# A change to a kernel

A Trainium2 kernel in raw Bass. Each change is traced through the code before it is run; then its result is given, and at the end why.

## The inputs

The reference program's inputs, by name, type and shape:

~~~text
x: float32 [8, 256, 256]
ctx_2048: float32 [8, 77, 512]
mask_BxS2_ik0: int32 [8, 77]
g_xattn: float32 [2]
g_ffn: float32 [2]
L0_xattn_b: float32 [1]
L0_ffn_gate_w: float32 [64, 256]
L0_ffn_gate_bias: float32 [64]
L0_ffn_Wg: float32 [64, 176, 256]
L0_ffn_Wu: float32 [64, 176, 256]
L0_ffn_Wd: float32 [64, 256, 176]
L0_ffn_Sg: float32 [352, 256]
L0_ffn_Su: float32 [352, 256]
L0_ffn_Sd: float32 [256, 352]
L1_xattn_w_qkv: float32 [768, 256]
L1_xattn_w_proj: float32 [256, 256]
L1_xattn_b_proj: float32 [256]
L1_ffn_norm_w: float32 [256]
L1_ffn_w1: float32 [1024, 256]
L1_ffn_w3: float32 [1024, 256]
L1_ffn_w2: float32 [256, 1024]
L1_ffn_gate_w: float32 [8, 256]
L1_ffn_a1: float32 [8, 16, 256]
L1_ffn_b1: float32 [8, 1024, 16]
L1_ffn_a3: float32 [8, 16, 256]
L1_ffn_b3: float32 [8, 1024, 16]
L1_ffn_a2: float32 [8, 16, 1024]
L1_ffn_b2: float32 [8, 256, 16]
~~~

## The kernel

This version passes the check below. Parts that the changes do not touch are left out, as marked.

~~~python
from contextlib import ExitStack
import concourse.bass as bass
from concourse import mybir
F32 = mybir.dt.float32
F32R = mybir.dt.float32r
BF16 = mybir.dt.bfloat16
FP16 = mybir.dt.float16
I32 = mybir.dt.int32
ALU = mybir.AluOpType
ACT = mybir.ActivationFunctionType
AX = mybir.AxisListType.X
P = 128
BATCH, SEQ, D = 8, 256, 256
# ... lines 14 to 16 left out
DC = D // P
NKEY = 77
# ... lines 19 to 24 left out
NPAR = P // (2 * DH1)
# ... lines 26 to 30 left out
NK1 = NKEY + SEQ
NKP = NK1 + NK1 % 2
# ... lines 33 to 58 left out
class Chain:
    def __init__(self, eng, sem):
        self.eng, self.sem, self.base, self.k = eng, sem, 0, 0
    def at(self, base):
# ... lines 63 to 71 left out
def after(eng, sem, count):
    if not (isinstance(count, int) and count <= 0):
        eng.wait_ge(sem, count)
def bass_flamingo(nc, A, out):
    with ExitStack() as ctx:
# ... lines 77 to 165 left out
        with ExitStack() as region:
            s = tensors(region)
            wqkv = s("wqkv", [P, DC, 3 * D])
            kqS = s("kqS", [P, DC, NPAR, SEQ])
            klow = s("klow", [P, 1])
            kraw = s("kraw", [P, HP1, NKEY])
            ktmp = s("ktmp", [P, HP1, NKEY])
# ... lines 173 to 175 left out
            kM = s("kM", [P, 2, HP1, NKP], F32R)
            wproj = s("wproj", [P, NG1, D])
            bproj = s("bproj", [P, D])
            qP = s("qP", [P, HP1, 2, SEQ], F32R)
            v1 = s("v1", [P, 2, 3, H1, DH1])
            nmx = s("nmx", [P, TB * H1])
            pD = s("pD", [P, AHEAD, NK1])
# ... lines 183 to 217 left out
        with ExitStack() as region:
            s = tensors(region)
            kA = s("kA", [P, BATCH * DC, HC0 * NKEY])
            vA = s("vA", [NKEY, BATCH, H0, DH0 + 1])
            maskI = s("maskI", [P, BATCH * NKEY], I32)
            bias0 = s("bias0", [P, BATCH, NKEY])
            bvec = s("bvec", [P, 1])
            sA = s("sA", [P, 2, H0, NKEY])
            mxA = s("mxA", [P, 2, H0])
            pA = s("pA", [P, 2, H0, NKEY])
            pTA = s("pTA", [NKEY, H0, P])
# ... lines 229 to 295 left out
        d_s, d_mx, d_exp, d_pt, d_eva, d_evd, d_pv, d_au, d_rec, d_rx, d_den, d_att, d_pr, d_x = (
            sem(n) for n in ("d_s", "d_mx", "d_exp", "d_pt", "d_eva", "d_evd", "d_pv", "d_au", "d_rec", "d_rx", "d_den", "d_att", "d_pr", "d_x"))
        d_kst, d_kc = sem("d_kst"), sem("d_kc")
        d_kl = [sem(f"d_kl{c}") for c in range(DC)]
# ... lines 300 to 320 left out
        PLACES_AT, FILL_AT = 4, 6
        FILLED_AT = FILL_AT + NT // 2
        BLOCKS = 16
        def blocks(eng, body, extra=1, load=None):
            def one_pass(first, i, steps):
                if load:
                    load(first)
                for n in range(steps):
                    body(first + n, i, n)
            one_pass(0, 0, BLOCKS)
            with eng.Fori(1, NBLK // BLOCKS - 1) as i:
                one_pass(BLOCKS * i, i, BLOCKS)
            one_pass(NBLK - BLOCKS, NBLK // BLOCKS - 1, BLOCKS - (NBLK - NRUN) + extra)
        def turn(i, n, slots):
            return (BLOCKS // slots) * i + n // slots
        def table(eng, row, first, n, low, high):
            _, values = nc.values_load_multi_w_load_instructions(
                row[0:1, bass.ds(first, n)], engines=[eng.engine], min_val=low, max_val=high,
                skip_runtime_bounds_check_because="the tables are clamped to these bounds when they are made")
            return values
        EARLY_B, LATE_B = slice(0, NT - 4), slice(NT - 4, NT)
        EARLY_E, LATE_E = slice(0, NT - 2 * TB), slice(NT - 2 * TB, NT)
        def inside(j):
            return not isinstance(j, int) or 0 <= j < NRUN
        def stores_of(q):
            return (NRUN - q + YS - 1) // YS
        STEPS = TB * H1
        CK = 3
        UNIT_AT = ((1,), (3, 4), (7, 8), (11, 12))
        FIRST_UNIT_AT = ((10,), (12, 13), (16, 17), (20, 21))
# ... lines 351 to 358 stand in the diff
        def unit_bank(b, j):
            n = len(FIRST_BANKS) if isinstance(b, int) and b == 0 else 1
            return FIRST_BANKS[j % n], j - n
        def unit_needs(j):
            return -1 if j < U_K else U_K - 1
        VALUES_AFTER = 2
        SCORE_BANKS = (0, 1, 7)
        def score_bank(k):
            return SCORE_BANKS[k % AHEAD]
        def last_in_bank(k):
            return k - AHEAD if k >= AHEAD else max(n for n in range(STEPS) if n % AHEAD == k) - STEPS
        REC_AT, COPY_AT, DEN_AT, ATT_AT = 0, 3, 5, 6
        REDUCE_AT, SUMS_AT, VE_AT, RSTD_AT = (9, 11, 14, 16), (13, 18), 20, 28
        FIRST_REDUCE_AT, FIRST_SUMS_AT, FIRST_VE_AT = (11, 13, 16, 18), (15, 20), 22
        SECOND_REDUCE_AT, SECOND_SUMS_AT, SECOND_VE_AT, SECOND_RSTD_AT, SECOND_NORM_AT = (0, 1, 2, 3), (4, 4), 5, 8, 9
        PROJ_AT, RES_AT = ((6, 7), (9, 10)), (8, 11)
        E_VE_AT, E_POW_AT, E_RSTD_AT, E_NORM_AT = 12, 14, 18, (19, 20)
        E_TURN_AT, E_COPY_AT, E_LOGITS_AT, E_TAKE_AT = (22, 24), (23, 25), 26, 27
        E_SUMS = 2
        SELECT_AT = (1, 3, 4, 5, 6, 7, 9, 10, 12, 13, 14)
        HEAD_HIGH_AT, HEAD_HALF_AT, HEAD_TURN_AT, HEAD_RANKS_AT, HEAD_LOW_AT, HEAD_COPY_AT = 4, 19, 21, 23, 25, 27
        HEAD_BANK = 2
        E_VE, E_POW, E_NORMED, E_LOGITS, E_TAKEN, E_STEPS = 1, 2, (3, 4), 9, 10, 10
        SEL_LESS, SEL_EXP, SEL_DONE, SEL_STEPS = 1, 2, 3, 3
        def e_turned(b, r):
            return E_STEPS * b + (6 if last_batch(b) else 5 + 2 * r)
        def e_copied(b, r):
            return E_STEPS * b + (7 + r if last_batch(b) else 6 + 2 * r)
        LATE_TURN_AT, LATE_LOGITS_AT, LATE_EXP_AT = 1, 2, 5
        LATE_SELECT_AT = {4: (0,), 5: (1, 2, 3), 6: (4, 5, 6), 7: (7, 8, 9, 10)}
        def at_step(b, k):
            b, k = (b - 1, k + STEPS) if k < 0 else (b + 1, k - STEPS) if k >= STEPS else (b, k)
# ... lines 391 to 396 left out
        def to_come(b):
            return not isinstance(b, int) or b < BATCH
        def last_batch(b):
            return isinstance(b, int) and b + 1 == BATCH
# ... lines 401 to 420 left out
        def _(sp):
# ... lines 422 to 430 left out
            for h in range(HC0):
                sp.dma_start(kA[h * DH0:(h + 1) * DH0, :, h * NKEY:(h + 1) * NKEY],
                             A["kA"][h].rearrange("d (n k) -> d n k", k=NKEY)).then_inc(ld_k, 16)
# ... lines 434 to 499 left out
            def load_values(b):
                if b >= 2:
                    sp.wait_ge(d_pv, H1 * (b - 1))
                sp.dma_start(v1[0:NKEY, b % 2, 0, :, :], A["ctx"][b][:, D:2 * D].rearrange("k (h d) -> k h d", h=H1)).then_inc(d_cv[b % 2], 16)
            def store_kq(b, m):
                sp.wait_ge(d_ea, UNITS * b + RESTS[m] + 1)
                sp.wait_ge(d_el, len(RESTS) * b + m + 1)
                if b:
                    sp.wait_ge(d_kl[1], KQ_LOAD * (2 * b - 1 + m))
# ... lines 509 to 512 left out
            def load_kq(b, m, c):
                n = KQ_COPIES * b + DC * m + c
                if n < DC:
                    sp.wait_ge(d_zero, ZERO_PIECES)
                after(sp, d_kc, n - DC + 1)
                sp.wait_ge(d_kst, KQ_STORE * (2 * b + m + 1))
                for x, parts in enumerate((K_PARTS, Q_PARTS)[m]):
                    for part in parts:
                        for e in range(2):
                            at = e * P // 2 + part * DH1
                            sp.dma_start(kqS[at:at + DH1, c, :, :], kq_part(m, x, e)[:, c, :, :]).then_inc(d_kl[c], 16)
# ... lines 524 to 588 left out
        def _(pool):
# ... lines 590 to 614 left out
            power(0, slice(0, NT // XG))
            power(1, slice(NT // XG, NT))
# ... lines 617 to 624 left out
            def s_sum(t, r):
                pool.wait_ge(s_y, t + 1)
                pool.wait_ge(b_n, NT)
                rows = x[:, bass.ds(t, 1), :].rearrange("p t d -> p (t d)")
                pool.tensor_tensor(rows, rows, yC[:, r, :], ALU.add).then_inc(s_add, 1)
# ... lines 630 to 704 left out
            own.at(own.k)
            own.link(pool.memset(kM[:, :, :, NK1:NKP].bitcast(F32), 0.0))
# ... lines 707 to 710 left out
                pool.tensor_tensor(r0D[:, s, :], veD[:, s, :], half[:, 0:2 * TB].rearrange("p (s t) -> p s t", s=2)[:, s, :], ALU.pow).then_inc(pow_ready, 1)
            power_d(4, slice(0, 1))
            for n in range(FIRST_GATHERS, TB * TOPK):
                gather_row(1, 1, *divmod(n, TOPK))
            def split(k):
                pool.wait_ge(r_ld[k % 2], 16 * (k // 2 + 1))
                raw = wraw[:, k % 2, :]
                if 4 <= k < 8:
                    raw = raw.rearrange("p (c n) -> p c n", c=2)[:, :, 0:ER + D]
                high, low = (w13[x][:, k // DC, k % DC, :] if k < 4 else
                             aw2[x][:, 2 * (k - 4):2 * (k - 3), :] if k < 8 else b13[x][:, k - 8, :]
                             for x in range(2))
                own.link(pool.tensor_copy(high, raw))
                def part(ap, j):
                    return ap[:, j:j + 1, :] if 4 <= k < 8 else ap[:, j * RAW // 2:(j + 1) * RAW // 2]
                own.step(pool.tensor_tensor(part(low, 0), part(raw, 0), part(high, 0).bitcast(F32), ALU.subtract))
                pool.tensor_tensor(part(low, 1), part(raw, 1), part(high, 1).bitcast(F32), ALU.subtract).then_inc(r_done, 1)
            def e_power(b):
                pool.wait_ge(e_in, E_STEPS * b + E_VE)
                tiles = slice(TB * b, TB * (b + 1))
                pool.tensor_tensor(r0[:, tiles], ve[:, tiles], half[:, tiles], ALU.pow).then_inc(e_in, 1)
            def context(b, r):
                pool.wait_ge(d_ctx, 16 * b + 16)
                if not (isinstance(b, int) and b < 2):
                    pool.wait_ge(d_s, STEPS * (b - 1))
                    pool.sem_inc(pool_turn, 1)
                rows = kM[:, r, :, 0:NKEY]
                pool.tensor_copy(rows, kraw[:]).then_inc(d_ck, 1)
                pool.wait_ge(d_ck, CK * b + 1)
# ... lines 740 to 745 stand in the diff
                    rows = x[:, bass.ds(TB * b + r, 1), :].rearrange("p t d -> p (t d)")
                    pool.tensor_tensor(rows, rows, bproj[:], ALU.add).then_inc(d_bias, 1)
            def spread_rec(b, g):
                pool.wait_ge(d_rec, NG1 * b + g + 1)
                after(pool, d_den, NG1 * b + g)
                pool.sem_inc(pool_turn, 1)
                pool.tensor_copy(recX[:], rec[:, g, :, :].rearrange("p h t -> p t h").unsqueeze(3).broadcast_to([P, TB, HG1, P // HG1])).then_inc(d_rx, 1)
            GATHER_STEP = STEPS // (TB * TOPK)
            SUM_AFTER = (TB * HG1 - GATHER_STEP, TB * HG1 + GATHER_STEP)
            def sum_rows(b, r):
                t, q = TB * b + r, TB * (b % 2) + r
                pool.wait_ge(k_ld[q], 16 * TOPK * (b // 2 + 1))
                pool.wait_ge(k_red, 2 * t)
                own.step(pool.tensor_tensor(yg[:, q, 0:2, :], yg[:, q, 0:2, :], yg[:, q, 4:6, :], ALU.add))
                own.link(pool.tensor_tensor(yg[:, q, 2:4, :], yg[:, q, 2:4, :], yg[:, q, 6:8, :], ALU.add))
                own.link(pool.tensor_tensor(yg[:, q, 0:2, :], yg[:, q, 0:2, :], yg[:, q, 2:4, :], ALU.add))
                after(pool, k_used, t - 2 * TB + 1)
                pool.tensor_tensor(ysum[:, q, :], yg[:, q, 0, :], yg[:, q, 1, :], ALU.add).then_inc(k_red, 2)
            def pool_batch(b, s, i):
                if b == 0:
                    pool.wait_ge(k_red, 2 * TB)
                    for k in range(FIRST_GATHERS):
                        gather_row(2, 0, 0, k)
                    power_d(5, slice(1, 2))
                    for k in range(FIRST_GATHERS, TOPK):
                        gather_row(2, 0, 0, k)
                    spread_rec(0, 0)
                    for k in range(TOPK):
                        gather_row(2, 0, 1, k)
                if to_come(b + 1):
                    add_bias(b + 1)
                for g in range(NG1):
                    for n in range(TB * TOPK // NG1):
                        at = TB * HG1 * g + GATHER_STEP * n
                        if to_come(b + 3):
                            gather_in_turn(b + 3, g * TB * TOPK // NG1 + n, STEPS * b + at)
                        if at in SUM_AFTER and b and to_come(b + 2):
                            sum_rows(b + 2, SUM_AFTER.index(at))
                        if at == (FIRST_VE_AT if b == 0 else VE_AT) and to_come(b + 2):
# ... lines 785 to 790 stand in the diff
                        split(g)
                    if b == BATCH - 2 and g < NG1 - 1:
                        split(4 + 2 * g)
                        split(5 + 2 * g)
                    if last_batch(b) and g == 0:
                        f_rest_nT(0)
                        f_masks(0)
                    if last_batch(b) and g == NG1 - 2:
                        f_rest_lT(0)
                if to_come(b + 2):
                    context(b + 2, s)
                if b == BATCH - 2:
                    own.link(pool.memset(triE[:], 1.0))
                    pool.affine_select(out=triE[:], in_=triE[:], compare_op=ALU.is_gt, fill=0.0, base=0,
                                       pattern=[[1, E1], [-1, E1]], channel_multiplier=0).then_inc(const_ready, 1)
            def f_masks(b):
                pool.wait_ge(e_sel, SEL_DONE + SEL_STEPS * (TB * b >= EARLY_E.stop))
                after(pool, f_low, LOW_STEPS * b)
                tiles = slice(TB * b, TB * (b + 1))
                for kind in range(3):
                    pool.tensor_copy(maskS[:, kind, :, :].rearrange("p t (e r) -> p t e r", e=E1),
                                     selE[:, kind, tiles, :].unsqueeze(3).broadcast_to([P, TB, E1, R1]))
                pool.tensor_copy(maskS[:, 3, :, :], rho[:, tiles].unsqueeze(2).broadcast_to([P, TB, ER])).then_inc(f_low, 1)
            def f_rest_nT(b):
                pool.wait_ge(f_nT, NT_STEPS * b + NT_HIGH)
                after(pool, f_h, FC1 * (b - 1))
                pool.tensor_tensor(nTE[1][:, b % 2, :, :], nA[:, b % 2, :, :], nTE[0][:, b % 2, :, :].bitcast(F32), ALU.subtract).then_inc(f_nT, 1)
            def f_rest_lT(b):
                pool.wait_ge(f_low, LOW_STEPS * b + LOW_HIGH)
                after(pool, f_d, FC1 * (b - 1))
                pool.tensor_tensor(lT[1][:, b % 2, :, :, :], lF, lT[0][:, b % 2, :, :, :].bitcast(F32), ALU.subtract).then_inc(f_low, 1)
            pool.wait_ge(ld_d, 64)
# ... lines 823 to 828 stand in the diff
            e_power(BATCH - 1)
            for b in range(1, BATCH):
                f_rest_nT(b)
                f_masks(b)
                f_rest_lT(b)
        @block.scalar
        def _(act):
            act.wait_ge(ld_small, 64)
            act.activation(tg[:], gates[:], ACT.Tanh).then_inc(tanh_ready, 1)
            def a_copy_nT(t, r):
                act.wait_ge(a_t, t + 1)
                after(act, a_s, t - 1)
                act.copy(nT[:, r, :, :], ps[:, 0, 0:D].rearrange("p (c n) -> p c n", c=DC)).then_inc(a_nT, 1)
            def a_softmax(t, r):
                act.wait_ge(a_sub, t + 1)
                after(act, a_pt, t - 1)
                act.activation(pA[:, r, :, :], sA[:, r, :, :], ACT.Exp).then_inc(a_exp, 1)
            def a_copy_pT(t):
                act.wait_ge(a_pt, t + 1)
                after(act, a_o, t)
                for c in range(DC):
                    act.copy(pTA[:, c * HC0:(c + 1) * HC0, :],
                             ps[0:NKEY, 5 + c, :].rearrange("p (h n) -> p h n", h=HC0)).then_inc(a_pT, 1)
            def a_step(t, r, i):
                a_copy_pT(t)
                if not (isinstance(t, int) and t + 3 >= NT):
                    a_copy_nT(t + 3, 1 - r)
                if not (isinstance(t, int) and t + 2 >= NT):
                    a_softmax(t + 2, r)
            for t in range(3):
# ... lines 859 to 863 left out
            def b_copy_nT(t):
# ... lines 865 to 867 left out
                act.copy(nT[:, r, :, :], ps[:, 3 * r, 0:D].rearrange("p (c n) -> p c n", c=DC)).then_inc(b_nT, 1)
# ... lines 869 to 874 left out
            def s_copy_xT(t, r):
                act.wait_ge(s_tx, t + 1)
                after(act, s_gu, 2 * t - 2)
                act.copy(xT[:, r, :, :], ps[:, 0, 0:D].rearrange("p (c n) -> p c n", c=DC)).then_inc(s_xT, 1)
# ... lines 879 to 882 left out
            def s_copy_hT(t):
                act.wait_ge(s_th, t + 1)
                after(act, c_dn, t)
                act.copy(hT[:], ps[0:IC, 4, :].rearrange("p (f c n) -> p f c n", f=2, c=2)).then_inc(s_hT, 1)
            def s_step(t, r, i):
                first = isinstance(t, int) and t == 0
                for f in range(2):
# ... lines 890 to 892 left out
                    act.copy(us[:, f, :], ps[:, 2 + f, I0:GU]).then_inc(s_u, 1)
# ... lines 894 to 906 left out
            def c_copy_xT(b, n):
# ... lines 908 to 911 left out
                act.copy(xT[:, n % 2, :, :], ps[:, n % 2, 0:D].rearrange("p (c n) -> p c n", c=DC)).then_inc(c_xT, 1)
# ... lines 913 to 916 left out
                if inside(j):
                    act.wait_ge(c_gu, j + 1)
                    after(act, c_h, j - 1)
                    act.activation(sg[:, n % 2, :], ps[:, 2 + n % 2, 0:I0], ACT.Silu).then_inc(c_silu, 1)
                c_copy_xT(j + 1, n + 1)
                if inside(j - 1):
                    if isinstance(j, int) and j == 1:
                        act.wait_ge(s_add, NT)
                    act.wait_ge(c_dn, NT + j)
                    act.wait_ge(c_w, j)
                    if not (isinstance(j, int) and j <= YS):
                        act.wait_ge(c_st[(n - 1) % YS], 16 * turn(i, n - 1, YS))
                    act.activation(yC[:, (n - 1) % YS, :], ps[:, 6 + (n - 1) % 2, 0:D], ACT.Copy,
                                   scale=wS[:, (n - 1) % XS:(n - 1) % XS + 1]).then_inc(c_y, 1)
                if inside(j - 2):
                    store_y(j - 2, n - 2)
            c_copy_xT(0, 0)
            blocks(act, c_step, extra=2)
            def d_unit(b, r, j):
                act.wait_ge(d_p, UNITS * b + j + 1)
                if j in RESTS:
                    after(act, d_kst, 2 * KQ_STORE * b)
                bank, _ = unit_bank(b, j)
                two = ps[:, bank, :].rearrange("p (c n) -> p c n", c=DC)
                if j < U_K:
                    i = act.copy(nTD[:], two)
                elif j == U_K:
                    i = act.copy(kqh[:, 0, :, :], two)
                elif j == U_V:
                    i = act.copy(v1[:, r, 1:3, :, :], ps[:, bank, :].rearrange("p (t h d) -> p t h d", t=TB, h=H1))
# ... lines 947 to 964 stand in the diff
                act.activation(pD[:, k % AHEAD, :], ps[:, score_bank(k), 0:NK1], ACT.Exp, bias=nmx[:, k:k + 1],
                               accum_out=den[:, k // TB // HG1, k // TB % HG1, k % TB:k % TB + 1]).then_inc(d_exp, 1)
            def d_copy_pT(b, k):
                h, t = k // TB, k % TB
                act.wait_ge(d_pt, STEPS * b + k + 1)
                after(act, d_pv, H1 * b + h - 2 * HPV + 1)
                act.copy(pT[:, h % (2 * HPV), :, t * P:(t + 1) * P], ps[:, 5 + k % 2, 0:3 * P].rearrange("p (c n) -> p c n", c=3)).then_inc(d_eva, 1)
            def d_copy_group(b, g):
                act.wait_ge(d_pv, H1 * b + HG1 * (g + 1))
                after(act, d_att, NG1 * b + g - 1)
                act.copy(attU[:, g % 2, :], ps[:, 4, 0:SEQ]).then_inc(d_au, 1)
            def f_high_nT(b, r, i):
                act.wait_ge(f_ld[r], 16 * (i + 1))
                after(act, f_h, FC1 * (b - 1))
                act.copy(nTE[0][:, r, :, :], nA[:, r, :, :]).then_inc(f_nT, 1)
            def f_copy_masks(b, r):
                act.wait_ge(f_low, LOW_STEPS * b + LOW_TURNED)
                after(act, f_out, OUT_STEPS * (b - 1))
                act.copy(maskT[:, r, 0:2, :], ps[:, 6, :].rearrange("p (k n) -> p k n", k=2))
                act.copy(maskT[:, r, 2:4, :], ps[:, 7, :].rearrange("p (k n) -> p k n", k=2)).then_inc(f_low, 1)
            def f_high_lT(b, r):
                act.wait_ge(f_low, LOW_STEPS * b + LOW_CHOSEN)
                after(act, f_d, FC1 * (b - 1))
                act.copy(lT[0][:, r, :, :, :], lF).then_inc(f_low, 1)
            def f_copy_half():
                act.wait_ge(f_half, 1)
                act.wait_ge(d_ck, CK * BATCH)
                act.copy(maskT[:, 0, 0:2, :], ps[:, HEAD_BANK, :].rearrange("p (k n) -> p k n", k=2)).then_inc(f_half, 1)
            def f_copy_rest():
                act.wait_ge(f_low, LOW_TURNED)
                act.copy(maskT[:, 0, 2:4, :], ps[:, HEAD_BANK, :].rearrange("p (k n) -> p k n", k=2)).then_inc(f_low, 1)
            def e_exp(tiles, phase):
                act.wait_ge(e_sel, SEL_STEPS * phase + SEL_LESS)
                act.activation(pr[:, tiles, :], pr[:, tiles, :], ACT.Exp).then_inc(e_sel, 1)
            def f_head(k):
                if k == SELECT_AT[0]:
                    e_exp(EARLY_E, 0)
                if k == HEAD_HIGH_AT:
                    act.wait_ge(d_p, UNITS * BATCH)
                    act.wait_ge(d_el, len(RESTS) * BATCH)
                    act.wait_ge(d_kst, 2 * KQ_STORE * BATCH)
                    f_high_nT(0, 0, 0)
                if k == HEAD_HALF_AT + 1:
                    f_copy_half()
                if k == HEAD_TURN_AT + 1:
                    f_copy_rest()
                if k == HEAD_COPY_AT:
                    act.wait_ge(d_s, STEPS * (BATCH - 1))
                    f_high_lT(0, 0)
            def d_batch(b, r, i):
                for k in range(STEPS):
                    if n := at_step(b, k + AHEAD - 1):
                        d_softmax(*n)
                    if last_batch(b):
                        f_head(k)
# ... lines 1020 to 1038 stand in the diff
            d_copy_group(BATCH - 1, NG1 - 1)
            def f_silu(b, f, second):
                n = chunk(b, f)
                act.wait_ge(f_d if second else f_h, n + 1)
                after(act, f_g2 if second else f_g1, n)
                act.activation(sl[:, int(second), :], ps[:, f % 4, 0:SEQ], ACT.Silu).then_inc(f_s2 if second else f_s1, 1)
            def f_high_g(b, f):
                n = chunk(b, f)
                act.wait_ge(f_g1, n + 1)
                act.wait_ge(f_g2, n + 1)
                after(act, f_dn, n - 1)
                act.copy(gT[0][:, f % 2, :, :], gg[:, f % 2, :, :]).then_inc(f_gh, 1)
                act.wait_ge(f_gs, n + 1)
                act.copy(gsT[0][:, f % 2, :], gsum[:, f % 2, :]).then_inc(f_gsh, 1)
            def f_batch(b, r, i):
                for f in range(FC1):
                    if f == LATE_EXP_AT and isinstance(b, int) and b == 0:
                        e_exp(LATE_E, 1)
                    if f == PREP_AT + 1 and not last_batch(b):
                        f_copy_masks(b + 1, 1 - r)
                    f_silu(b, f, False)
                    if f == LOW_AT + 1 and not last_batch(b):
                        f_high_lT(b + 1, 1 - r)
                    if n := chunk_back(b, f, 1):
                        f_silu(*n, True)
                        f_high_g(*n)
                    if f == OUT_AT and not last_batch(b):
                        f_high_nT(b + 1, 1 - r, i + r)
            batches(act, f_batch)
            f_silu(BATCH - 1, FC1 - 1, True)
            f_high_g(BATCH - 1, FC1 - 1)
        @block.tensor
        def _(pe):
# ... lines 1072 to 1082 left out
            def a_scores(t, r, b):
                pe.wait_ge(a_nT, t + 1)
                after(pe, a_sub, t - 1)
                for c in range(DC):
                    last = mm(ps[:, 1 + 2 * r + c, 0:HC0 * NKEY], nT[:, r, c, :], kA[:, bass.ds(DC * b + c, 1), :], True, True)
                last.then_inc(a_s, 1)
            def a_step(t, r, i):
                pe.wait_ge(a_exp, t + 1)
                after(pe, a_pT, 2 * t)
                for h in range(H0):
                    last = pe.transpose(ps[0:NKEY, 5 + h // HC0, (h % HC0) * P:(h % HC0 + 1) * P], pA[:, r, h, :], ident[:])
# ... lines 1094 to 1136 left out
            def transpose_rows(slot, bank, at=0):
                for c in range(DC):
                    last = pe.transpose(ps[:, bank, at + c * P:at + (c + 1) * P], xg[:, slot, c * P:(c + 1) * P], ident[:])
                return last
            def transpose_h(slot, bank, at=0):
                for c in range(2):
                    last = pe.transpose(ps[0:IC, bank, at + c * P:at + (c + 1) * P], hC[:, slot, c * IC:(c + 1) * IC], ident[:])
# ... lines 1144 to 1272 left out
            def d_unit(b, j, parts=(0, 1)):
# ... lines 1274 to 1284 left out
                elif j in (U_K, U_Q):
                    at = D if j == U_K else 0
                    for g in parts:
                        for c in range(DC):
                            last = mm(ps[:, bank, g * SEQ:(g + 1) * SEQ], wqkv[:, c, at + g * P:at + (g + 1) * P], nTD[:, c, :], c == 0, c == DC - 1)
# ... lines 1290 to 1295 left out
            def d_scores(b, k, s):
                h, t = k // TB, k % TB
                if k % (STEPS // DC) == 0:
                    pe.wait_ge(d_kc, KQ_COPIES * (b + 1) - (k == 0))
                if k == 0:
                    pe.wait_ge(d_ck, CK * (b + 1))
                after(pe, d_exp, STEPS * b + last_in_bank(k) + 1)
                mm(ps[:, score_bank(k), 0:NKP], qP[:, h // 2, h % 2, t * P:(t + 1) * P], kM[:, s, h // 2, :], True, True).then_inc(d_s, 1)
            KEYS_AT = (0, NKEY, NKEY + P)
            def d_transpose(b, k):
                pe.wait_ge(d_exp, STEPS * b + k + 1)
                after(pe, d_eva if k % 2 else d_evd, H1 * b + k // 2)
                for c, at in enumerate(KEYS_AT):
                    last = pe.transpose(ps[:, 5 + k % 2, c * P:(c + 1) * P], pD[:, k % AHEAD, at:at + P], ident[:])
                last.then_inc(d_pt, 1)
            def d_values(b, h0, s, i):
# ... lines 1312 to 1318 left out
                for c, rows in enumerate((NKEY, P, P)):
                    for h in range(h0, h0 + HPV):
                        q = h % HG1
                        last = mm(ps[32 * q:32 * q + DH1, 4, 0:SEQ], v1[0:rows, s, c, h, :], pT[0:rows, h % (2 * HPV), c, :], c == 0, c == 2)
# ... lines 1323 to 1348 left out
            def e_logits(b, bank, at):
                pe.wait_ge(ld_e, 16 * 5)
                pe.wait_ge(e_in, e_copied(b, TB - 1))
                for r in range(TB):
                    for c in range(DC):
                        last = mm(ps[:, bank, at + r * E1:at + (r + 1) * E1], nTs[:, c, r * P:(r + 1) * P], ga13[:, c, 0:E1], c == 0, c == DC - 1)
                last.then_inc(e_in, 1)
            def head_masks(kind):
                for j in range(2):
                    for t in range(TB):
                        at = j * SEQ + t * P
                        last = pe.transpose(ps[:, HEAD_BANK, at:at + P], maskS[:, kind + j, t, :], ident[:])
# ... lines 1361 to 1387 left out
            def d_batch(b, s, i):
                for k in range(STEPS):
                    if n := at_step(b, k + AHEAD):
                        d_scores(*n, s if k + AHEAD < STEPS else 1 - s)
# ... lines 1392 to 1400 left out
                    for j, steps in enumerate(unit_at(b)):
                        if k in steps and not last_batch(b):
# ... lines 1403 to 1408 left out
                    if last_batch(b):
# ... lines 1410 to 1442 left out
            def f_masks(b):
# ... lines 1444 to 1446 left out
                for kind in range(4):
                    for t in range(TB):
                        at = (kind % 2) * SEQ + t * P
                        last = pe.transpose(ps[:, 6 + kind // 2, at:at + P], maskS[:, kind, t, :], ident[:])
# ... lines 1451 to 1493 left out
            def f_batch(b, r, i):
                for f in range(FC1):
# ... lines 1496 to 1507 left out
                    if f == PREP_AT and not last_batch(b):
                        f_masks(b + 1)
                    if f == LOW_AT and not last_batch(b):
# ... lines 1511 to 1517 left out
        def _(dve):
            own, sub, norms = Chain(dve, dve_own), Chain(dve, dve_sub), Chain(dve, dve_norms)
            total = [0]
            def begin():
                own.at(total[0])
            def end():
                total[0] += own.k
                own.at(total[0])
            def per_tile(t, n):
                own.at(total[0] + n * t)
# ... lines 1528 to 1552 left out
            def first_stats(g0, g1, phase):
                tiles = slice(g0 * NT // XG, g1 * NT // XG)
# ... lines 1555 to 1568 left out
            def a_less_max(t, r, b):
                dve.wait_ge(a_s, t + 1)
                after(dve, a_exp, t - 1)
                sub.at(2 * t)
                sub.link(dve.tensor_tensor(sA[:, r, :, :].rearrange("p (c h) k -> p c h k", c=DC),
                                           ps[:, 1 + 2 * r:3 + 2 * r, 0:HC0 * NKEY].rearrange("p c (h k) -> p c h k", h=HC0),
                                           bias0[:, bass.ds(b, 1), :].unsqueeze(2).broadcast_to([P, DC, HC0, NKEY]), ALU.add))
                sub.link(dve.tensor_reduce(mxA[:, r, :], sA[:, r, :, :], AX, ALU.max))
                dve.tensor_tensor(sA[:, r, :, :], sA[:, r, :, :], mxA[:, r, :].unsqueeze(2).broadcast_to([P, H0, NKEY]),
                                  ALU.subtract).then_inc(a_sub, 1)
            def a_step(t, r, i):
# ... lines 1580 to 1582 left out
                own.at(total[0] if first else total[0] + 3 * t - 1)
# ... lines 1584 to 1632 left out
            def choose(tiles):
                nt = tiles.stop - tiles.start
                groups = slice(tiles.start * NG, tiles.stop * NG)
# ... lines 1636 to 1673 left out
            for half_of in (slice(0, NT // 2), slice(NT // 2, NT)):
# ... lines 1675 to 1756 left out
            def clear(n):
                if n < DC:
                    dve.memset(kqS[:, n, :, :], 0.0).then_inc(d_zero, 1)
                    return
                h, c = divmod(n - DC, DC)
                rows = qP[h * (P // 2):(h + 1) * (P // 2), c * NPAR:(c + 1) * NPAR, 1 - h, :]
                dve.memset(rows.bitcast(F32), 0.0).then_inc(d_zero, 1)
# ... lines 1764 to 1769 left out
            def e_ve_in(b):
                tiles = slice(TB * b, TB * (b + 1))
# ... lines 1772 to 1775 left out
            def e_rstd(b):
                tiles = slice(TB * b, TB * (b + 1))
# ... lines 1778 to 1782 left out
            def e_copy(b, r, bank, at):
# ... lines 1784 to 1786 left out
                dve.tensor_tensor(nTs[:, :, r * P:(r + 1) * P], ps[:, bank, at:at + D].rearrange("p (c n) -> p c n", c=DC),
                                  nwP[:].unsqueeze(2).broadcast_to([P, DC, P]), ALU.mult).then_inc(e_in, 1)
            def e_take(b, bank, at):
                dve.wait_ge(e_in, E_STEPS * b + E_LOGITS)
                dve.tensor_copy(lg[:, TB * b:TB * (b + 1), :], ps[:, bank, at:at + TB * E1].rearrange("p (t e) -> p t e", t=TB)).then_inc(e_in, 1)
            def select(tiles, phase, gt, eq, part):
                nt = tiles.stop - tiles.start
                flat = slice(tiles.start * E1, tiles.stop * E1)
# ... lines 1795 to 1841 left out
            def d_reduce(b, s, r, part):
# ... lines 1843 to 1846 left out
                cols = slice(part * D // 2, (part + 1) * D // 2)
                dve.tensor_reduce(ysum[:, q, cols], yg[:, q, :, cols].rearrange("p k d -> p d k"), AX, ALU.add).then_inc(k_red, 1)
            def d_sum(b, s, r):
                t = TB * b + r
                sub.at(sum_step(b) + r)
                dve.wait_ge(k_red, 2 * t + 2)
                dve.scalar_tensor_tensor(out=x[:, bass.ds(t, 1), :], in0=ysum[:, TB * s + r, None, :], scalar=tg[:, 2:3],
                                         in1=x[:, bass.ds(t, 1), :], op0=ALU.mult, op1=ALU.add).then_inc(k_used, 1)
                dve.wait_ge(k_used, t + 1)
                sub.step(dve.bn_stats(stD[:, s, r, :], x[:, bass.ds(t, 1), :].rearrange("p t d -> p (t d)")))
            def d_ve(b, s):
                sub.at(sum_step(b) + TB)
                sub.wait()
                for r in range(TB):
                    sub.step(dve.bn_aggr(mvD[:, s, r, :], stD[:, s, r, :]))
                sub.wait()
                dve.tensor_scalar(veD[:, s, :], mvD[:, s, :, 1], LN_EPS, None, ALU.add).then_inc(ve_ready, 1)
            def d_rstd(b, s):
                sub.at(sum_step(b) + 2 * TB)
                newton(pow_ready, b + 4, r0D[:, s, :], r1D[:, s, :], veD[:, s, :], rstdD[:, s, :], 1.0, sub)
            def d_norm(b, s):
                for r in range(TB):
                    after(dve, d_p, UNITS * (b - 1) + 1)
                    after(dve, e_in, E_STEPS * (b - 2))
                    dve.tensor_scalar(nS[:, r, None, :], x[:, bass.ds(TB * b + r, 1), :], mvD[:, s, r, 0:1],
                                      rstdD[:, s, r:r + 1], ALU.subtract, ALU.mult).then_inc(d_n, 1)
            def d_rest(b, j):
                dve.wait_ge(d_ea, UNITS * b + j + 1)
                after(dve, d_kst, 2 * KQ_STORE * b)
                m = int(j == U_Q)
                dve.scalar_tensor_tensor(out=kql[:, m, :, :], in0=ps[:, unit_bank(b, j)[0], :].rearrange("p (c n) -> p c n", c=DC),
                                         scalar=float(DH1) ** -0.5 if m else 1.0, in1=kqh[:, m, :, :].bitcast(F32),
                                         op0=ALU.mult, op1=ALU.subtract).then_inc(d_el, 1)
            def d_max(b, k):
                dve.wait_ge(d_s, STEPS * b + k + 1)
                dve.tensor_reduce(nmx[:, k:k + 1], ps[:, score_bank(k), 0:NK1], AX, ALU.max, negate=True).then_inc(d_mx, 1)
            def d_copy_pT(b, k):
                h, t = k // TB, k % TB
                dve.wait_ge(d_pt, STEPS * b + k + 1)
                after(dve, d_pv, H1 * b + h - 2 * HPV + 1)
                dve.tensor_copy(pT[:, h % (2 * HPV), :, t * P:(t + 1) * P], ps[:, 5 + k % 2, 0:3 * P].rearrange("p (c n) -> p c n", c=3)).then_inc(d_evd, 1)
            def d_rec_group(b, g):
                dve.wait_ge(d_exp, STEPS * b + TB * HG1 * (g + 1))
                after(dve, d_rx, NG1 * (b - 1) + g + 1)
                dve.reciprocal(rec[:, g, :, :], den[:, g, :, :]).then_inc(d_rec, 1)
            def d_att_out(b, g):
                dve.wait_ge(d_au, NG1 * b + g + 1)
                dve.wait_ge(d_den, NG1 * b + g + 1)
                after(dve, d_pr, TB * b)
                dve.tensor_tensor(attN[:, g, :], attU[:, g % 2, :], ps[:, 3, 0:SEQ], ALU.mult).then_inc(d_att, 1)
            def d_residual(b, r):
                t = TB * b + r
                own.at(total[0] + t)
                dve.wait_ge(d_pr, t + 1)
                dve.wait_ge(d_bias, t + 1)
                dve.scalar_tensor_tensor(out=x[:, bass.ds(t, 1), :], in0=ps[:, 3, None, D:2 * D], scalar=tg[:, 1:2],
                                         in1=x[:, bass.ds(t, 1), :], op0=ALU.mult, op1=ALU.add).then_inc(d_x, 1)
                dve.wait_ge(d_x, t + 1)
                own.step(tile_stats(t))
            def second_batch(k):
                if k in SECOND_REDUCE_AT:
                    d_reduce(1, 1, *divmod(SECOND_REDUCE_AT.index(k), 2))
                for r in range(TB):
                    if k == SECOND_SUMS_AT[r]:
                        d_sum(1, 1, r)
                if k == SECOND_VE_AT:
# ... lines 1913 to 1933 left out
            def d_batch(b, r, i):
                for k in range(STEPS):
# ... lines 1936 to 1942 left out
                        d_att_out(*n)
                    if b == 0:
                        second_batch(k)
                    if k == (SECOND_NORM_AT if b == 0 else 0) and not last_batch(b):
                        d_norm(b + 1, 1 - r)
                    if to_come(b + 2):
                        reduce_at, sums_at, ve_at = (FIRST_REDUCE_AT, FIRST_SUMS_AT, FIRST_VE_AT) if b == 0 else (REDUCE_AT, SUMS_AT, VE_AT)
                        if k in reduce_at and b == 0:
                            d_reduce(b + 2, r, *divmod(reduce_at.index(k), 2))
                        if k in sums_at:
                            d_sum(b + 2, r, sums_at.index(k))
                        if k == ve_at:
                            d_ve(b + 2, r)
                        if k == RSTD_AT:
                            d_rstd(b + 2, r)
                    for t in range(TB):
                        if k == RES_AT[t] and not (isinstance(b, int) and b == 0):
                            d_residual(b - 1, t)
                    if b:
                        e_step(b - 1, k)
                    if last_batch(b):
                        if k == SELECT_AT[0]:
                            dve.wait_ge(d_p, UNITS * BATCH)
                            dve.wait_ge(d_kst, 2 * KQ_STORE * BATCH)
                            dve.wait_ge(d_s, STEPS * (BATCH - 1))
                        if k in SELECT_AT:
                            select(EARLY_E, 0, gtE, eqE, SELECT_AT.index(k))
                        if k == HEAD_LOW_AT:
                            f_low_in(0, 0, HEAD_BANK)
                    for j in RESTS:
                        if k == unit_at(b)[j][-1] + 2 and not last_batch(b):
                            d_rest(b + 1, j)
            dve.tensor_scalar(bproj[:], bproj[:], tg[:, 1:2], None, ALU.mult).then_inc(d_gate, 1)
            dve.wait_ge(c_y, NRUN)
            dve.wait_ge(c_hT, NRUN)
            dve.memset(ps[:, 4, 0:SEQ], 0.0).then_inc(d_zero, 1)
            dve.wait_ge(s_add, NT)
            def d_first(b):
                for r in range(TB):
                    for part in range(2):
                        d_reduce(b, b, r, part)
                    d_sum(b, b, r)
                d_ve(b, b)
                d_rstd(b, b)
            d_first(0)
            d_norm(0, 0)
            for j in RESTS:
                d_rest(0, j)
            for k in range(AHEAD):
                d_max(0, k)
            for b in range(BATCH):
                d_batch(b, b % 2, b // 2)
            d_att_out(BATCH - 1, NG1 - 1)
            for t in range(TB):
                d_residual(BATCH - 1, t)
            e_ve_in(BATCH - 1)
            e_rstd(BATCH - 1)
            for r in range(TB):
                e_norm(BATCH - 1, r)
            total[0] += NT
            def f_gated(b, f, second):
                n = chunk(b, f)
                dve.wait_ge(f_s2 if second else f_s1, n + 1)
                if not second:
                    after(dve, f_gl, n - 1)
                dve.tensor_tensor(gg[:, f % 2, int(second), :], sl[:, int(second), :], ps[:, f % 4, SEQ:2 * SEQ], ALU.mult).then_inc(f_g2 if second else f_g1, 1)
            def f_sum(b, r, f):
                n = chunk(b, f)
                dve.wait_ge(f_g2, n + 1)
                after(dve, f_gs, n)
                dve.tensor_tensor(g2r[:], gg[:, f % 2, 1, :], maskT[:, r, 3, :], ALU.mult).then_inc(f_gr, 1)
                dve.wait_ge(f_gr, n + 1)
                after(dve, f_gsl, n - 1)
                dve.tensor_tensor(gsum[:, f % 2, :], gg[:, f % 2, 0, :], g2r[:], ALU.add).then_inc(f_gs, 1)
            def f_rest_g(b, f):
                n = chunk(b, f)
                dve.wait_ge(f_gh, n + 1)
                after(dve, f_dn, n - 1)
                dve.tensor_tensor(gT[1][:, f % 2, :, :], gg[:, f % 2, :, :], gT[0][:, f % 2, :, :].bitcast(F32), ALU.subtract).then_inc(f_gl, 1)
                dve.wait_ge(f_gsh, n + 1)
# ... lines 2023 to 2035 left out
            def f_batch(b, r, i):
                for f in range(FC1):
# ... lines 2038 to 2047 left out
                    if f == LOW_AT + 1 and not last_batch(b):
# ... lines 2049 to 2062 left out
def kernel(**inputs):
# ... lines 2064 to 2069 left out
    def stack_rows(k):
        o = np.zeros((BATCH, 2, half_rows, HP1, NKEY), k.dtype)
        for part in range(3):
            o[:, :, part * DH1:(part + 1) * DH1] = k
        return o.reshape(BATCH, P, HP1, NKEY)
# ... lines 2075 to 2087 left out
    arrays = {
        "x": g["x"].reshape(T, D),
        "ctx": ctx,
        "kA": ctx[:, :, 0:D].reshape(BATCH, NKEY, DC, HC0, DH0).transpose(3, 4, 0, 2, 1).reshape(HC0, DH0, -1),
        "kD": stack_rows(ctx[:, :, 0:D].reshape(BATCH, NKEY, HP1, 2, DH1).transpose(0, 3, 4, 2, 1)),
# ... lines 2093 to 2115 left out
~~~

## The check

Each version is built for the chip and then run in the instruction-level simulator with its race detector on. The run must end, and the outputs must be finite and agree with the reference within bounds. A version can fail by a data race, a semaphore race, a deadlock, NaN or inf, wrong values, a read of memory that it has not written, or a refusal by the build. The simulator fills memory that was never written with NaN and refuses most reads of bytes that still belong to an earlier tile.

## Change 1, to the kernel above

~~~diff
--- before.py
+++ after.py
@@ -351,8 +351,8 @@
         U_K, U_Q, U_V = 1, 2, 3
         K_PARTS, Q_PARTS = ((0, 2), (1,)), ((0, 1), (2,))
         KQ_LOAD, KQ_STORE, KQ_COPIES = 16 * 2 * NPART, 16 * 2, 2 * DC
-        KQ_AT, FIRST_KQ_AT = ((11, 0), (12, 1), (16, 2)), ((20, 0), (21, 1), (25, 2))
-        LAST_KQ_AT = 1
+        KQ_AT, FIRST_KQ_AT = ((12, 0), (14, 1), (18, 2)), ((20, 0), (22, 1), (26, 2))
+        LAST_KQ_AT = 2
         ZERO_PIECES = 6
         RESTS = (U_K, U_Q)
         FIRST_BANKS = (2, 5, 6)
@@ -740,6 +740,18 @@
                 pool.tensor_tensor(ktmp[:], rows.bitcast(F32), klow[:].unsqueeze(2).broadcast_to([P, HP1, NKEY]), ALU.mult).then_inc(d_ck, 1)
                 pool.wait_ge(d_ck, CK * b + 2)
                 pool.tensor_tensor(rows, kraw[:], ktmp[:], ALU.subtract).then_inc(d_ck, 1)
+            def place_rows(b, r, n):
+                m, c = divmod(n, DC)
+                pool.wait_ge(d_kl[c], KQ_LOAD * (2 * b + m + 1))
+                pairs_of = slice(c * NPAR, (c + 1) * NPAR)
+                if m == 0:
+                    i = pool.tensor_copy(kM[:, r, pairs_of, NKEY:NK1], kqS[:, c, :, :])
+                else:
+                    after(pool, d_s, STEPS * (b - 1) + (c + 1) * STEPS // DC)
+                    for h in range(2):
+                        rows = slice(h * (P // 2), (h + 1) * (P // 2))
+                        i = pool.tensor_copy(qP[rows, pairs_of, h, :], kqS[rows, c, :, :])
+                i.then_inc(d_kc, 1)
             def add_bias(b):
                 pool.wait_ge(d_n, TB * b + TB)
                 for r in range(TB):
@@ -785,6 +797,11 @@
                             power_d(b + 6, slice(s, s + 1))
                         if at == E_POW_AT and b:
                             e_power(b - 1)
+                        if at == LAST_KQ_AT and b:
+                            place_rows(b, s, KQ_COPIES - 1)
+                        for step, k in FIRST_KQ_AT if b == 0 else KQ_AT:
+                            if at == step and to_come(b + 1):
+                                place_rows(b + 1, 1 - s, k)
                     if b or g:
                         spread_rec(b, g)
                     if b == BATCH - 3:
@@ -823,6 +840,8 @@
             context(0, 0)
             pool.wait_ge(d_gate, 1)
             add_bias(0)
+            for k in range(KQ_COPIES):
+                place_rows(0, 0, k)
             context(1, 1)
             for b in range(BATCH):
                 pool_batch(b, b % 2, b // 2)
@@ -947,18 +966,6 @@
                 else:
                     i = act.activation(kqh[:, 1, :, :], two, ACT.Copy, scale=float(DH1) ** -0.5)
                 i.then_inc(d_ea, 1)
-            def d_rows(b, r, n):
-                m, c = divmod(n, DC)
-                act.wait_ge(d_kl[c], KQ_LOAD * (2 * b + m + 1))
-                pairs_of = slice(c * NPAR, (c + 1) * NPAR)
-                if m == 0:
-                    i = act.copy(kM[:, r, pairs_of, NKEY:NK1], kqS[:, c, :, :])
-                else:
-                    after(act, d_s, STEPS * (b - 1) + (c + 1) * STEPS // DC)
-                    for h in range(2):
-                        rows = slice(h * (P // 2), (h + 1) * (P // 2))
-                        i = act.copy(qP[rows, pairs_of, h, :], kqS[rows, c, :, :])
-                i.then_inc(d_kc, 1)
             def d_softmax(b, k):
                 act.wait_ge(d_mx, STEPS * b + k + 1)
                 after(act, d_pt, STEPS * b + last_in_bank(k) + 1)
@@ -1020,19 +1027,12 @@
                     for j, steps in enumerate(unit_at(b)):
                         if k == steps[-1] + 1 and not last_batch(b):
                             d_unit(b + 1, 1 - r, j)
-                    if k == LAST_KQ_AT and not (isinstance(b, int) and b == 0):
-                        d_rows(b, r, KQ_COPIES - 1)
-                    for at, n in (FIRST_KQ_AT if isinstance(b, int) and b == 0 else KQ_AT):
-                        if k == at and not last_batch(b):
-                            d_rows(b + 1, 1 - r, n)
                     if k % 2:
                         d_copy_pT(b, k)
                     if n := group_end(b, k, COPY_AT):
                         d_copy_group(*n)
             for j in range(UNITS):
                 d_unit(0, 0, j)
-            for n in range(KQ_COPIES):
-                d_rows(0, 0, n)
             for k in range(AHEAD - 1):
                 d_softmax(0, k)
             batches(act, d_batch)
~~~

### Trace

1. The diff in order.
   - Constants: `KQ_AT` goes from steps 11, 12, 16 to 12, 14, 18. `FIRST_KQ_AT` goes to 20, 22, 26 and `LAST_KQ_AT` to 2.
   - Pool gains `place_rows`: it waits on `d_kl[c]` and `d_s`, reads `kqS`, writes `kM` columns `NKEY:NK1` or `qP`, and increments `d_kc`.
   - `pool_batch` calls it for copy 3 of batch b and copies 0 to 2 of batch b+1.
   - The pool prologue makes four calls between `add_bias(0)` and `context(1, 1)`.
   - ACT loses `d_rows`, its calls in `d_batch` and its four prologue calls.

2. Do the new steps ever equal `at`? `RSTD_AT` 28 and the E steps up to 27 fit STEPS = 32, hence TB = 2, H1 = 16, HG1 = 4, NG1 = 4. `sum_rows` folds eight rows, so TOPK = 8. Then `GATHER_STEP` = 32 // 16 = 2 and `at` = 8g + 2n with n in 0..3, which is every even number from 0 to 30. Steps 2, 12, 14, 18, 20, 22 and 26 are all met once. The old odd 11 and 1 would have been missed, which explains their new numbers.

3. Count of `d_kc`. The prologue gives 4. Batch 0 adds copies 0, 1, 2 of batch 1 (total 7). Batch 1 adds copy 3 at step 2 (8), then three for batch 2 (11). Batch 7 adds only copy 3, giving 32. PE waits for `KQ_COPIES * (b + 1) - (k == 0)`: 7 for the first score of batch 1 and 8 at k = 16. Pool is the only incrementer. The counts agree.

4. Operands. Pool reads float32 `kqS` in SBUF and writes F32R `kM` or `qP` in SBUF, the same kind of copy as `pool.tensor_copy(rows, kraw[:])`. No PSUM is touched. The halves start at partitions 0 and 64, and the shape is [64, 4, 256] on each side. Legal.

5. Can the load semaphore be met early? One (m, c) load is three parts times two e, six DMAs, 96 counts. `load_kq` waits for `d_kc` >= n - 1 before refilling `kqS[:, c]`, so only one group per c is in flight, and `KQ_LOAD * (2 * b + m + 1)` needs all of it.

6. Is one increment enough for the two `qP` copies? Only the second carries `then_inc(d_kc, 1)`. The Trainium skill, in its GPSIMD reference, warns that cores may run ahead into the next Pool instruction, and says an instruction completes only when all eight cores are done, idle ones still sending a dummy request. Each core reaches the second copy after its share of the first, so the completion that fires `d_kc` follows both. Neither copy reads the other's output. `f_masks` on this queue already signals four copies by the last.

7. WAR on `kM`. ACT had learned that old scores were done from `d_mx`; the m = 0 branch has no `d_s` wait. What stops Pool overwriting slot 1-s while batch b-1 is still being scored? `context(b + 1, ...)` at the end of `pool_batch(b - 1)` waits `d_s` >= 32·b, covering every score of batch b-1. For b+1 = 2, `context(2, 0)` in batch 0 waits for 32. Slots 0 and 1 have no earlier batch for b = 0 and 1. Closed by `pool.wait_ge(d_s, STEPS * (b - 1))`. The context columns 0:77 and the pad are disjoint from 77:333.

8. WAR on `qP`. For batch b+1, copy 2, the wait is 32b + 16: scores 0 to 15 use h 0 to 7, pairs 0 to 3, exactly `pairs_of` for c = 0. Copy 3 at step 2 of the next batch waits for all 32. The zeroed halves, `1 - h`, are different bytes. The older region's users of `qP` are ordered through `d_kl`, since SP waited for `d_zero`, `d_ea` and `d_el`.

9. Does Pool now block itself? In the prologue, loads need `d_ea` and `d_el` from units of batch 0; those need `d_n` and earlier Pool work only, and SP's second loads need `d_kc` 1 and 2, given by copies 0 and 1. In batch 0, step 20 needs K stored: units at 12 and 13, ACT 14, DVE 15. DVE's first `d_att_out` needs `spread_rec(0, 0)`, issued before. Step 26 needs Q: DVE at 19. `power_d(6)` at 22 needs DVE near step 22, whose group 1 reciprocal was spread at the end of g = 1.

10. Middle trip, b = 3: step 2 places copy 3, needed by PE only at k = 16. Step 12 needs DVE step 6, step 18 needs DVE step 10 and `d_s` 112. `spread_rec(3, 1)` comes after step 14, and its consumer is near step 22. `context(5, 1)` wants all scores of batch 3, whose inputs are placed. No cycle. The SP batch order is left out.

11. Last batch, removed ACT order. `f_high_nT(0, 0, 0)` at k = 4 writes `nTE[0]` after waits for `d_p`, `d_el`, `d_kst` and `f_ld`. ACT's own read of `kqS` used to precede it at k = 1. Now Pool's last read (copy 31) is not named, and PE's `d_kc` 32 wait comes only at k = 16, so ACT at k = 4 does not inherit it. Does `nTE[0]` slot 0 lie on `kqS` or `qP`? That layout, and the waits before the `nA` load, are left out; no printed line shows an overlap.

12. Other late writers: `maskT` at k = 20 follows `d_softmax` of score 22, whose PE chain holds `d_kc` 32. DVE's `select` writes started at k = 1 and the first ones, at k = 1 and 3, were not ordered after ACT's copy, so those avoid those bytes already. DVE at 25 has seen scores past 16. Likely closed.

13. DRAM scratch reuse: `store_kq` needs old c = 0 loads done; `load_kq` has waited `d_kc` past that copy, and Pool waited for `d_kl[0]` before it. The same chain holds with Pool in it.

14. Weighing: counts, steps, WAR waits and queue order all close. The riskiest new access is the `kM` write without its own `d_s` wait, closed by the wait in `context`. The residue is a possible race between Pool's last `kqS` read and ACT's early `nTE` write, which depends on an unseen layout. The forecast is a pass.

Verdict before the run: it passes the check (chance of passing: 75 in 100).

### Result

The version failed with a data race.

~~~text
RaceCondition: Serialization hazard (Pool instruction with Q7 core 4 reading SBUF partitions 64-79 then Pool instruction with Q7 core 0 reading SBUF partitions 64-79): the earlier instruction completes at semaphore $196 >= 128 and engine Pool has only waited for $196 >= 0 when the current instruction issues; two Q7 cores both reading, or both writing, the same 16 SBUF partitions at the same time can corrupt data and hang the Pool engine (seen on trn2 hardware). Make the Pool engine wait for the earlier instruction's completion before it issues the current one.
Earlier instruction:
I-4311 :  PL DMACopy out=[dt.float32@yg_set+5888:[[8192, 128], [1, 256]]] in=[dt.float32@y_rows_set:[[256, 24448], [1, 256]], dt.int32@slotG_set+23:[[128, 128], [1, 1]], R[Pool_last_index_4309]] queue=qPoolDynamic mode=Copy oob_is_err=True cce_op=AluOpType.bypass single_packet=False ant_dge_precooked=False  update:S[k_ld2]+=16
Current instruction:
I-4353 :  PL TensorCopy out=[dt.float32r@qP_set+262400:[[4096, 64], [512, 4], [1, 256]]] in=[dt.float32@kqS_set+131072:[[2048, 64], [1, 1024]]]  update:S[d_kc]++1
~~~

## Trying a fix

The message sets the gather of `slotG` column 23 against the `qP` copy that starts at partition 64. The earlier instruction, I-4311, reads 128 partitions, so core 4 reads 64-79. In the current one, I-4353, cores count from the operand's start, so core 0 reads 64-79. Semaphore $196, `k_ld2`, reaches 128 when eight gathers are done, and Pool has waited only for 0. The change brought this in when `rows = slice(h * (P // 2), (h + 1) * (P // 2))` moved from ACT to Pool; step 4 called those starts legal and stopped there. Waiting for this gather alone would leave other Pool neighbours exposed on both sides. The repair should make both copies start at partition 0 and put zeros in the unused half. A per-partition mask does that. It fits in the `kM` pad of slot 1, whose score column nobody reads. Step 11's open ACT order is closed too.

~~~diff
--- before.py
+++ after.py
@@ -704,5 +704,9 @@
                 gather_row(1, 1, 0, k)
             own.at(own.k)
-            own.link(pool.memset(kM[:, :, :, NK1:NKP].bitcast(F32), 0.0))
+            own.link(pool.memset(kM[:, :, :, NK1:NKP].bitcast(F32), 1.0))
+            for h in range(2):
+                keep = kM[:, 1, h, NK1:NKP].bitcast(F32)
+                own.link(pool.affine_select(out=keep, in_=keep, compare_op=ALU.is_gt, fill=0.0, base=P // 2 - h * (P - 1),
+                                            pattern=[[1, 1]], channel_multiplier=2 * h - 1))
             pool.memset(r0[:], 0.0).then_inc(const_ready, 1)
             pool.wait_ge(const_ready, 3)
@@ -750,6 +754,6 @@
                     after(pool, d_s, STEPS * (b - 1) + (c + 1) * STEPS // DC)
                     for h in range(2):
-                        rows = slice(h * (P // 2), (h + 1) * (P // 2))
-                        i = pool.tensor_copy(qP[rows, pairs_of, h, :], kqS[rows, c, :, :])
+                        keep = kM[:, 1, h, NK1:NKP].bitcast(F32).unsqueeze(2).broadcast_to([P, NPAR, SEQ])
+                        i = pool.tensor_tensor(qP[:, pairs_of, h, :], kqS[:, c, :, :], keep, ALU.mult)
                 i.then_inc(d_kc, 1)
             def add_bias(b):
@@ -1011,4 +1015,5 @@
                     act.wait_ge(d_el, len(RESTS) * BATCH)
                     act.wait_ge(d_kst, 2 * KQ_STORE * BATCH)
+                    act.wait_ge(d_kc, KQ_COPIES * BATCH)
                     f_high_nT(0, 0, 0)
                 if k == HEAD_HALF_AT + 1:
~~~

Both `qP` writes now cover 128 partitions, so each core keeps its own 16. The mask is 1 on the half kept and 0 elsewhere, and `kqS` is zeroed where nothing is loaded. Slot 1 stays live through batch 7, and no tensor grows. From batch 1 on, the existing `d_s` wait covers the wider writes against PE's score reads. The risks are `affine_select` on one column, the added ACT wait and a late tenant of `kqS` in left-out lines. A pass is more likely than not. Chance of passing: 70 in 100.

The patched version was refused by the build.

~~~text
DOES NOT COMPILE: [INTERNAL_ERROR] [NCC_INLA001] Unhandled exception with message: === BIR verification failed ===
Reason: Instruction output is consumed by FP32r matmult I-18396 but is not rounded to FP32r
Instruction: I-4299
Opcode: TensorScalarAffineSelect
Instruction Source: (TensorScalarAffineSelect: I-4299)Source Kernel "kernel:"File "kernel.py",line 709
Output index: 0
Argument AP:
Access Pattern: [[5344,128],[1,1]]
Offset: 3005
Memory Location: {kM}@SB<0,78240>(128x21376)#Internal DebugInfo: <kM||[128, 2, 8, 334]>
[cut]
~~~

### A second try, on top of the first

The build stopped before the race detector ran, so the first cause is neither confirmed nor refuted; the patch fell short in how it stored the mask. I-4299 is the new `affine_select`. Its output at offset 3005 is 334 * 9 - 1 in the row of `kM`, the pad column of slot 1, pair 0. `keep` was bitcast to F32 there, yet matmul I-18396 reads the same tensor as FP32r and demands a rounded producer. The old `memset` through the same bitcast had passed. The tail of the message is cut. The mask can therefore be made in plain float32 and put into the pad by an instruction whose output is F32R, as `pool.tensor_copy(rows, kraw[:])` does. After `context(0, 0)` the scratch `ktmp` is free until `context(1, 1)`, once `d_ck` has reached `CK`.

~~~diff
--- before.py
+++ after.py
@@ -704,9 +704,5 @@
                 gather_row(1, 1, 0, k)
             own.at(own.k)
-            own.link(pool.memset(kM[:, :, :, NK1:NKP].bitcast(F32), 1.0))
-            for h in range(2):
-                keep = kM[:, 1, h, NK1:NKP].bitcast(F32)
-                own.link(pool.affine_select(out=keep, in_=keep, compare_op=ALU.is_gt, fill=0.0, base=P // 2 - h * (P - 1),
-                                            pattern=[[1, 1]], channel_multiplier=2 * h - 1))
+            own.link(pool.memset(kM[:, :, :, NK1:NKP].bitcast(F32), 0.0))
             pool.memset(r0[:], 0.0).then_inc(const_ready, 1)
             pool.wait_ge(const_ready, 3)
@@ -843,4 +839,11 @@
             pool.wait_ge(ld_d, 64)
             context(0, 0)
+            pool.wait_ge(d_ck, CK)
+            own.link(pool.memset(ktmp[:, 0:2, 0:1], 1.0))
+            for h in range(2):
+                keep = ktmp[:, h, 0:1]
+                own.link(pool.affine_select(out=keep, in_=keep, compare_op=ALU.is_gt, fill=0.0, base=P // 2 - h * (P - 1),
+                                            pattern=[[1, 1]], channel_multiplier=2 * h - 1))
+            own.link(pool.tensor_copy(kM[:, 1, 0:2, NK1:NKP], ktmp[:, 0:2, 0:1]))
             pool.wait_ge(d_gate, 1)
             add_bias(0)
~~~

The pad now has an F32R producer of the kind already used for the context rows, and `affine_select` touches only float32 scratch. Each step waits for the one before it through `own.link`, and PE reads the pad only after `d_kc`. The masked copies, untested so far, have F32R outputs as well. Risks are the count of the `own` chain across left-out lines and a late tenant of `kqS` or `qP`. A pass is somewhat more likely than not. Chance of passing: 70 in 100.

The patched version passed the check.

The run confirms that copies starting at partition 0 with a half mask clear the hazard, and that the pad's F32R producer satisfies the build; it was not run on a chip. The patch cures the fault and keeps the copies on Pool. The added `act.wait_ge(d_kc, KQ_COPIES * BATCH)` was not tested alone and may order ACT more than needed. "Each step waits" through `own.link` rests on left-out lines of `Chain`. `clear`'s zeroing of `qP` is now redundant.

## Why change 1 failed

Two Q7 cores may not both read, or both write, the same 16 partitions at once, even when the buffers differ. That rule comes from the message. Before the change ACT made these copies, and ACT has no Q7 cores, so the same half slices were harmless there. A chip would be exposed too: the message says corruption and a Pool hang were seen on trn2 hardware.

The trace in hindsight. Step 4 went wrong. It noted "The halves start at partitions 0 and 64" and closed with "Legal", never asking which cores serve a Pool operand that starts at 64.

Step 6 cited the warning about cores running ahead, but tested only whether one copy reads the other's output, and only between the two copies. It did not compare them with Pool neighbours in other buffers. The printed `for n in range(FIRST_GATHERS, TB * TOPK)` with `gather_row(1, 1, ...)`, ahead of the prologue copies with no printed `k_ld` wait between, would have shown one. After them `context(1, 1)` reads full-height `kraw`, with core 4 on 64-79 and no printed wait for the `h = 1` copy: a likely second pair, not run.

The counts in steps 2, 3, 7 and 8 recount correctly. Step 11's doubt about ACT's early `nTE` write is not the reported fault. The patched version orders that write with a `d_kc` wait, but no run shows that the bytes overlap. Step 14 repeated the miss: it said that queue order closes and named the `kM` write as the riskiest new access, while the access that failed was the `kqS` read that starts at partition 64.

To carry over. When a compute instruction is put on Pool, map its Q7 cores from the partition where each operand starts. Compare that map with those of the neighbouring Pool instructions and Pool-issued gathers, whatever their buffers.
